# A change to a kernel

A Trainium2 kernel in Tile for eight cores. Each change is traced through the code before it is run; then its result is given, and at the end why.

## The reference

~~~python
import numpy as np
import jax
import jax.numpy as jnp
def _softmax(x, axis=-1):
    return jax.nn.softmax(x, axis=axis)
def _gelu(x):
    return jax.nn.gelu(x, approximate=True)
def _silu(x):
    return jax.nn.silu(x)
def _sigmoid(x):
    return jax.nn.sigmoid(x)
def _layernorm(x, axis=-1, eps=1e-05):
    m = jnp.mean(x, axis=axis, keepdims=True)
    v = jnp.var(x, axis=axis, keepdims=True)
    return (x - m) / jnp.sqrt(v + eps)
def _scatter_add(tgt, idx, src, axis=0):
    return tgt.at[idx].add(src)
def _segment_sum(src, seg, n):
    return jax.ops.segment_sum(src, seg, n)
kernel_name = 'mk_metaformer_d1_conv_nchw512_r4_9f839a'
def setup_float32(seed: int=0):
    np.random.seed(seed)
    _w = jnp.asarray
    def _rec_inputs():
        import jax
        import jax.numpy as jnp
        _gk = jax.random.key(0)
        x = -0.0003957 + 1 * jax.random.normal(jax.random.fold_in(_gk, 1), (8, 128, 56, 56), jnp.float32)
        return x
    x = _rec_inputs()
    def _L0_conv_setup():
        import jax, jax.numpy as jnp
        import numpy as np
        KSZ = 7
        HEADS = 16
        DIM = 128
        key = jax.random.key(0)
        k0, k1, k2, k3 = jax.random.split(key, 4)
        B, C, H, W = (8, DIM, 56, 56)
        x = jax.random.normal(k0, (B, C, H, W), jnp.float32)
        qkv_w = jax.random.normal(k1, (3 * C, C), jnp.float32) * 0.02
        rpb = jax.random.normal(k2, (HEADS, 2 * KSZ - 1, 2 * KSZ - 1), jnp.float32) * 0.02
        proj_w = jax.random.normal(k3, (C, C), jnp.float32) * 0.02
        proj_b = jnp.zeros((C,), jnp.float32)
        return {'x': x, 'qkv_w': qkv_w, 'rpb': rpb, 'proj_w': proj_w, 'proj_b': proj_b}
    _L0_conv_all = _L0_conv_setup()
    _L0_conv_in = {k: v for k, v in _L0_conv_all.items() if k in ('qkv_w', 'rpb', 'proj_w', 'proj_b')}
    del _L0_conv_all
    def _L0_ffn_setup():
        import jax, jax.numpy as jnp
        import numpy as np
        TOP_K = 2
        key = jax.random.key(0)
        ks = jax.random.split(key, 6)
        B, T, C, E, H = (4, 1024, 128, 8, 512)
        x = jax.random.normal(ks[0], (B, T, C), dtype=jnp.float32)
        W_router = jax.random.normal(ks[1], (C, E), dtype=jnp.float32) * 0.02
        W1 = jax.random.normal(ks[2], (E, C, H), dtype=jnp.float32) * 0.02
        b1 = jnp.zeros((E, H), dtype=jnp.float32)
        W2 = jax.random.normal(ks[3], (E, H, C), dtype=jnp.float32) * 0.02
        b2 = jnp.zeros((E, C), dtype=jnp.float32)
        return {'x': x, 'W_router': W_router, 'W1': W1, 'b1': b1, 'W2': W2, 'b2': b2}
    _L0_ffn_all = _L0_ffn_setup()
    _L0_ffn_in = {k: v for k, v in _L0_ffn_all.items() if k in ('W_router', 'W1', 'b1', 'W2', 'b2')}
    del _L0_ffn_all
    return {'x': x, 'L0_conv_qkv_w': _L0_conv_in['qkv_w'], 'L0_conv_rpb': _L0_conv_in['rpb'], 'L0_conv_proj_w': _L0_conv_in['proj_w'], 'L0_conv_proj_b': _L0_conv_in['proj_b'], 'L0_ffn_W_router': _L0_ffn_in['W_router'], 'L0_ffn_W1': _L0_ffn_in['W1'], 'L0_ffn_b1': _L0_ffn_in['b1'], 'L0_ffn_W2': _L0_ffn_in['W2'], 'L0_ffn_b2': _L0_ffn_in['b2']}
def reference_float32(x, L0_conv_qkv_w, L0_conv_rpb, L0_conv_proj_w, L0_conv_proj_b, L0_ffn_W_router, L0_ffn_W1, L0_ffn_b1, L0_ffn_W2, L0_ffn_b2):
    import jax
    import jax.numpy as jnp
    def _L0_conv_ref(x, qkv_w, rpb, proj_w, proj_b):
        import jax, jax.numpy as jnp
        import numpy as np
        KSZ = 7
        HEADS = 16
        DIM = 128
        B, C, H, W = x.shape
        h, d = (HEADS, C // HEADS)
        scale = d ** (-0.5)
        r = KSZ // 2
        xf = x.transpose(0, 2, 3, 1)
        qkv = (xf @ qkv_w.T).reshape(B, H, W, 3, h, d).transpose(3, 0, 4, 1, 2, 5)
        q, k, v = (qkv[0] * scale, qkv[1], qkv[2])
        si = jnp.clip(jnp.arange(H) - r, 0, H - KSZ)
        sj = jnp.clip(jnp.arange(W) - r, 0, W - KSZ)
        ii = jnp.arange(H)
        jj = jnp.arange(W)
        logits = []
        for a in range(KSZ):
            ka = jnp.take(k, si + a, axis=2)
            bias_i = rpb[:, si + a - ii + (KSZ - 1)]
            for c in range(KSZ):
                kac = jnp.take(ka, sj + c, axis=3)
                bj = sj + c - jj + (KSZ - 1)
                l = jnp.einsum('bhijd,bhijd->bhij', q, kac) + bias_i[:, :, bj][None]
                logits.append(l)
        logits = jnp.stack(logits, axis=-1)
        attn = jax.nn.softmax(logits, axis=-1)
        out = jnp.zeros_like(q)
        t = 0
        for a in range(KSZ):
            va = jnp.take(v, si + a, axis=2)
            for c in range(KSZ):
                vac = jnp.take(va, sj + c, axis=3)
                out = out + attn[..., t, None] * vac
                t += 1
        out = out.transpose(0, 2, 3, 1, 4).reshape(B, H, W, C)
        y = out @ proj_w.T + proj_b
        return y.transpose(0, 3, 1, 2)
    def _L0_ffn_ref(x, W_router, W1, b1, W2, b2):
        import jax, jax.numpy as jnp
        import numpy as np
        TOP_K = 2
        B, T, C = x.shape
        E = W_router.shape[1]
        x_flat = x.reshape(B * T, C)
        logits = x_flat @ W_router
        probs = jax.nn.softmax(logits, axis=-1)
        topk_p, topk_i = jax.lax.top_k(probs, TOP_K)
        topk_p = topk_p / topk_p.sum(axis=-1, keepdims=True)
        combine = (jax.nn.one_hot(topk_i, E, dtype=x_flat.dtype) * topk_p[..., None]).sum(axis=1)
        out = jnp.zeros_like(x_flat)
        for e in range(E):
            h = jax.nn.relu(x_flat @ W1[e] + b1[e])
            y = h @ W2[e] + b2[e]
            out = out + combine[:, e:e + 1] * y
        return out.reshape(B, T, C)
    def _gn(v, G=32, eps=1e-05):
        B_, C_, H_, W_ = v.shape
        g = v.reshape(B_, G, C_ // G, H_, W_)
        m = jnp.mean(g, axis=(2, 3, 4), keepdims=True)
        s = jnp.var(g, axis=(2, 3, 4), keepdims=True)
        return ((g - m) / jnp.sqrt(s + eps)).reshape(v.shape)
    def _ln_c(v, eps=1e-06):
        m = jnp.mean(v, axis=1, keepdims=True)
        s = jnp.var(v, axis=1, keepdims=True)
        return (v - m) / jnp.sqrt(s + eps)
    def _ln_t(v, eps=1e-05):
        m = jnp.mean(v, axis=-1, keepdims=True)
        s = jnp.var(v, axis=-1, keepdims=True)
        return (v - m) / jnp.sqrt(s + eps)
    def _to_tokens(v):
        B_, C_, H_, W_ = v.shape
        return v.reshape(B_, C_, H_ * W_).transpose(0, 2, 1)
    def _from_tokens(t, like):
        B_, C_, H_, W_ = like.shape
        return t.transpose(0, 2, 1).reshape(B_, C_, H_, W_)
    x = x + _L0_conv_ref(_ln_c(x), L0_conv_qkv_w, L0_conv_rpb, L0_conv_proj_w, L0_conv_proj_b)
    t = _to_tokens(x)
    t = t + _L0_ffn_ref(_ln_t(t), L0_ffn_W_router, L0_ffn_W1, L0_ffn_b1, L0_ffn_W2, L0_ffn_b2)
    x = _from_tokens(t, x)
    return x
_drawn_inputs = setup_float32
def setup_float32(seed=0):
    import zlib
    import numpy as np
    out = dict(_drawn_inputs(seed))
    spreads = {'L0_conv_proj_b': (0.0, 0.1), 'L0_ffn_b1': (0.0, 0.376), 'L0_ffn_b2': (0.0, 0.1)}
    factors = {'L0_conv_qkv_w': 5.569, 'L0_conv_rpb': 8.0, 'L0_conv_proj_w': 5.564}
    for name, (base, spread) in spreads.items():
        noise = np.random.default_rng([zlib.crc32(name.encode()), seed]).standard_normal(out[name].shape)
        drawn = base * np.exp(spread * noise) if base else spread * noise
        out[name] = jnp.asarray(drawn.astype(out[name].dtype))
    for name, factor in factors.items():
        out[name] = (out[name] * factor).astype(out[name].dtype)
    return out
def setup_inputs():
    return {k: jnp.asarray(v).astype(jnp.bfloat16) for k, v in setup_float32(0).items()}
def reference(**inputs):
    out = reference_float32(**{k: v.astype(jnp.float32) for k, v in inputs.items()})
    return jax.tree.map(lambda v: v.astype(jnp.bfloat16), out)
~~~

## The kernel

This version passes the check below.

~~~python
import contextlib
import numpy as np
import ml_dtypes
from concourse import mybir
import concourse.bass as bass
from collections import deque
BF = mybir.dt.bfloat16
F32 = mybir.dt.float32
AF = mybir.ActivationFunctionType
ALU = mybir.AluOpType
AX = mybir.AxisListType
STARTS = [5 * i for i in range(10)]
QR = [(0, 8)] + [(5 * i + 3, 5 * i + 8) for i in range(1, 9)] + [(48, 56)]
QW = [(0, 8), (3, 8), (3, 11)]
def ctype(i):
    return 0 if i == 0 else (2 if i == 9 else 1)
def input_shard_spec():
    return {"x": (("core_a", "core_b", "hbm"), None, None, None)}
KCOLS = {}
def consts(nc):
    parts = []
    def put(name, m):
        m = m.reshape(128, -1)
        off = sum(p.shape[1] for p in parts)
        KCOLS[name] = (off, m.shape[1])
        parts.append(m.astype(np.float32))
    put("ident", np.eye(128))
    put("cen", np.eye(128) - 1.0 / 128)
    put("ones", np.full((128, 1), 1.0 / 128))
    e4 = np.zeros((128, 4, 32))
    for h in range(4):
        e4[:, h, 8 * h:8 * h + 8] = 1
    put("e4", e4)
    drop = np.eye(128)
    drop[127, :] = -1
    drop[:, 127] = 0
    put("drop", drop)
    mk = np.zeros((11, 11, 11, 11))
    for q in range(11):
        s = min(max(q - 3, 0), 4)
        for r in range(11):
            t = min(max(r - 3, 0), 4)
            mk[s:s + 7, t:t + 7, q, r] = 1
    put("mk", np.concatenate([mk.reshape(121, 121), np.zeros((7, 121))], 0))
    b16 = np.zeros((128, 16))
    b16[np.arange(128), np.arange(128) // 8] = 1
    put("b16", b16)
    put("one1", np.ones((128, 128)))
    big = np.concatenate(parts, 1)
    f = np.zeros((128, 20), np.float32)
    for p in range(128):
        f[p, (p % 32) // 8] = 8 ** -0.5
    f[:, 8] = 1e-6
    f[:, 9] = 1e-5
    f[:127, 10] = 1
    f[127, 11] = 1
    f[:, 12:20] = 8 - np.arange(8)
    return nc.inline_tensor(big.astype(ml_dtypes.bfloat16), "k_big"), nc.inline_tensor(f, "k_f")
SEC_MID = [[0, 1, 2], [3, 4, 5, 6], [7, 8, 9]]
NRM_MID = [2, 1]
SEC_EDGE = [[0, 1], [2, 3, 4], [5, 6, 7], [8, 9]]
NRM_EDGE = [2, 2]
GUARD = 32.0
def runs(sec):
    out = []
    for b in sec:
        if out and ctype(out[-1][0]) == ctype(b):
            out[-1].append(b)
        else:
            out.append([b])
    return out
def width(b):
    return QR[b][1] - QR[b][0]
def kernel(tc, ins, outs):
    nc = tc.nc
    x_d, wqkv_d, rpb_d = ins["x"], ins["L0_conv_qkv_w"], ins["L0_conv_rpb"]
    wp_d, pb_d = ins["L0_conv_proj_w"], ins["L0_conv_proj_b"]
    wr_d, w1_d, b1_d = ins["L0_ffn_W_router"], ins["L0_ffn_W1"], ins["L0_ffn_b1"]
    w2_d, b2_d = ins["L0_ffn_W2"], ins["L0_ffn_b2"]
    out_d = outs[0]
    kbig, kf_d = consts(nc)
    NCH, CH = 7, 448
    stk = contextlib.ExitStack()
    with stk:
        per = stk.enter_context(tc.sbuf_pool(name="per", bufs=1))
        wk = stk.enter_context(tc.sbuf_pool(name="wk", bufs=2))
        evp = stk.enter_context(tc.sbuf_pool(name="ev", bufs=3))
        wk1 = stk.enter_context(tc.sbuf_pool(name="wk1", bufs=1))
        ptp = stk.enter_context(tc.sbuf_pool(name="pt", bufs=4))
        bigp = stk.enter_context(tc.psum_pool(name="big", bufs=2))
        odp = stk.enter_context(tc.psum_pool(name="od", bufs=1))
        pyp = stk.enter_context(tc.psum_pool(name="py", bufs=1))
        msp = stk.enter_context(tc.psum_pool(name="ms", bufs=2))
        nc.scalar.preload_act_table_set("natural_log_exp_and_others")
        xb = per.tile([128, 3136], BF, name="xb")
        xv = x_d[0].rearrange("c h w -> c (h w)")
        kb = per.tile([128, kbig.shape[1]], BF, name="kb")
        kf = per.tile([128, 20], F32, name="kf")
        wraw = per.tile([128, 4, 128], BF, name="wraw")
        PADF, PADB, RW = 128, 192, 2776
        rscr = nc.dram_tensor("rpb_scr", [1, PADF + 2704 + PADB], BF)
        nc.sync.dma_start(out=rscr[:, PADF:PADF + 2704], in_=rpb_d[:, :, :].rearrange("(o h) a b -> o (h a b)", o=1))
        zpad = per.tile([1, PADB], BF, name="zpad")
        nc.vector.memset(zpad[:], 0.0)
        nc.scalar.dma_start(out=rscr[:, 0:PADF], in_=zpad[:, 0:PADF])
        nc.scalar.dma_start(out=rscr[:, PADF + 2704:], in_=zpad[:])
        nc.sync.dma_start(out=xb[:, 0:896], in_=xv[:, 0:896])
        nc.scalar.dma_start(out=kb[:], in_=kbig[:, :])
        nc.sync.dma_start(out=wraw[:, 0:3, :], in_=wqkv_d[:, :].rearrange("(t o) i -> o t i", t=3))
        nc.scalar.dma_start(out=wraw[:, 3, :], in_=wp_d[:, :])
        rpt = per.tile([16, 169], BF, name="rpt")
        nc.sync.dma_start(out=rpt[:], in_=rpb_d[:, :, :].rearrange("h a b -> h (a b)"))
        nc.scalar.dma_start(out=kf[:], in_=kf_d[:, :])
        pb = per.tile([128, 1], BF, name="pb")
        with nc.allow_non_contiguous_dma("small"):
            nc.sync.dma_start(out=pb[:], in_=pb_d[:].rearrange("(p o) -> p o", o=1))
        pbf = per.tile([128, 1], F32, name="pbf")
        nc.gpsimd.tensor_copy(pbf[:], pb[:])
        rsh = per.tile([128, RW], BF, name="rsh")
        for ky in range(11):
            src = rscr[:, PADF - 72 + 13 * ky:PADF - 72 + 13 * ky + RW]
            src = bass.AP(tensor=src.tensor, offset=src.offset, ap=[[1, 11], [1, RW]])
            (nc.sync, nc.scalar)[ky % 2].dma_start(out=rsh[11 * ky:11 * ky + 11, :], in_=src)
        nc.sync.dma_start(out=xb[:, 896:1792], in_=xv[:, 896:1792])
        nc.sync.dma_start(out=xb[:, 1792:3136], in_=xv[:, 1792:3136])
        def K(name):
            o, n = KCOLS[name]
            return kb[:, o:o + n]
        ident, cen, ones, drop, b16, one1 = K("ident"), K("cen"), K("ones"), K("drop"), K("b16"), K("one1")
        e4 = K("e4").rearrange("p (h c) -> p h c", h=4)
        mk = K("mk")
        w1 = per.tile([128, 8, 512], BF, name="w1")
        w127 = [evp.tile([128, 8, CH], BF, name="ev")[:].rearrange("p a b -> p (a b)")[:, 0:2048].rearrange("p (e h) -> p e h", e=4) for _ in range(2)]
        w2 = per.tile([128, 8, 4, 128], BF, name="w2")
        nc.sync.dma_start(out=w1[:], in_=w1_d[:, :, :].rearrange("e c h -> c e h"))
        s = w1_d[0, 127:128, :]
        for k in range(2):
            nc.sync.dma_start(out=w127[k], in_=bass.AP(tensor=s.tensor, offset=s.offset + k * 4 * 128 * 512, ap=[[0, 128], [128 * 512, 4], [1, 512]]))
        for e in range(8):
            nc.sync.dma_start(out=w2[:, e], in_=w2_d[e].rearrange("(t p) c -> p t c", p=128))
        b2 = per.tile([8, 128], BF, name="b2")
        nc.sync.dma_start(out=b2[:], in_=b2_d[:, :])
        wrr = per.tile([128, 8], BF, name="wrr")
        nc.sync.dma_start(out=wrr[:], in_=wr_d[:, :])
        vps = [per.tile([128, 10, 4, 128], BF, name=f"vp{i}") for i in range(2)]
        for v in vps:
            nc.gpsimd.memset(v[:], 0.0)
        wT = per.tile([128, 4, 128], BF, name="wT")
        wm = wk.tile([128, 3, 1], F32, name="wm")
        wc = wk.tile([128, 4, 128], BF, name="wc")
        nc.vector.tensor_reduce(wm[:], wraw[:, 0:3, :], axis=AX.X, op=ALU.add)
        nc.vector.tensor_scalar(wm[:], wm[:], -1.0 / 128, None, op0=ALU.mult)
        nc.vector.tensor_tensor(wc[:, 0:3], wraw[:, 0:3, :], wm[:].to_broadcast([128, 3, 128]), op=ALU.add)
        nc.vector.tensor_copy(wc[:, 3, :].rearrange("p (j h d) -> p h j d", h=4, j=4), wraw[:, 3, :].rearrange("p (h j d) -> p h j d", h=4, j=4))
        tp = msp.tile([128, 4, 128], BF, name="ms")
        for t in range(4):
            nc.tensor.transpose(tp[:, t], wc[:, t, :], ident)
        nc.scalar.copy(wT[:], tp[:])
        def rstd_a(src, c0, n):
            T = 4 * n
            s = slice(c0 * CH, (c0 + n) * CH)
            sq = wk1.tile([128, 2 * CH], BF, name="sq")
            nc.vector.tensor_mul(sq[:, 0:n * CH], src[:, s], src[:, s])
            st = msp.tile([128, T, 2], F32, name="ms")
            for t in range(T):
                u = c0 * CH + 112 * t
                nc.tensor.matmul(st[0:112, t, 0:1], src[:, u:u + 112], ones, start=True, stop=True)
                nc.tensor.matmul(st[0:112, t, 1:2], sq[:, 112 * t:112 * t + 112], ones, start=True, stop=True)
            return st
        def rstd_b(st, n, ei):
            T = 4 * n
            P = slice(0, 112)
            sv = wk.tile([128, 12, 2], F32, name="sv")
            v = wk.tile([128, 12], F32, name="var")
            rs = wk.tile([128, 12], F32, name="rs")
            hi = wk.tile([128, 2, 12], BF, name="hi")
            nc.vector.tensor_copy(sv[P, 0:T], st[P])
            nc.vector.tensor_mul(v[P, 0:T], sv[P, 0:T, 0], sv[P, 0:T, 0])
            nc.vector.tensor_sub(v[P, 0:T], sv[P, 0:T, 1], v[P, 0:T])
            nc.vector.tensor_scalar(v[P, 0:T], v[P, 0:T], 0.0, None, op0=ALU.max)
            nc.scalar.activation(v[P, 0:T], v[P, 0:T], AF.Ln, bias=kf[P, 8 + ei:9 + ei])
            nc.scalar.activation(rs[P, 0:T], v[P, 0:T], AF.Exp, scale=-0.5)
            nc.vector.tensor_copy(hi[P, 0, 0:T], rs[P, 0:T])
            nc.vector.tensor_sub(hi[P, 1, 0:T], rs[P, 0:T], hi[P, 0, 0:T])
            return hi
        def rstd_c(hi, src, dst, c, cl):
            rb = msp.tile([128, CH], F32, name="ms")
            for t in range(4):
                for k in range(2):
                    nc.tensor.matmul(rb[:, 112 * t:112 * t + 112], hi[0:112, k, 4 * cl + t:4 * cl + t + 1].to_broadcast([112, 128]),
                                     ident[0:112, 0:112], start=k == 0, stop=k == 1)
            nc.vector.tensor_mul(dst, src[:, c * CH:c * CH + CH], rb[:])
        x1 = per.tile([128, 3136], BF, name="x1")
        kts = per.tile([128, 10, 616], BF, name="kts")
        xns = per.tile([128, 10, 616], BF, name="xns")
        qbd = per.tile([128, 4, 3136], BF, name="qbd")
        rmx = [per.tile([128, 2], F32, name=f"rmx{i}") for i in range(4)]
        safe = [per.tile([128, 1], F32, name=f"safe{i}") for i in range(4)]
        fl = [per.tile([1, 1], F32, name=f"fl{i}") for i in range(4)]
        rok = per.tile([1, 1], F32, name="rok")
        GR = [(0, 2), (2, 2), (4, 2), (6, 1)]
        def pre_qk(c, sqs, cl, xn):
            s = slice(c * CH, c * CH + CH)
            xs = slice(cl * CH, cl * CH + CH)
            ps = bigp.tile([128, 2, 512], F32, name="big")
            for t in range(2):
                nc.tensor.matmul(ps[:, t, 0:CH], wT[:, t, :], xn[:, xs], start=True, stop=True)
            qt = wk.tile([128, CH], BF, name="qt")
            nc.scalar.copy(qt[:], ps[:, 0, 0:CH])
            a = xn[:, cl * CH:cl * CH + 1]
            src = bass.AP(tensor=a.tensor, offset=a.offset, ap=[list(a.ap[0]), [5, 10], [56, 8], [1, 11]])
            nc.vector.tensor_copy(xns[:, :, 88 * c:88 * c + 88].rearrange("p b (r x) -> p b r x", r=8), src)
            a = ps[:, 1, 0:1]
            src = bass.AP(tensor=a.tensor, offset=a.offset, ap=[list(a.ap[0]), [5, 10], [56, 8], [1, 11]])
            nc.scalar.copy(kts[:, :, 88 * c:88 * c + 88].rearrange("p b (r x) -> p b r x", r=8), src)
            for h in range(4):
                nc.vector.tensor_scalar(qbd[:, h, s], qt[:], kf[:, h:h + 1], None, op0=ALU.mult)
            nc.scalar.activation(sqs[:, 1, cl * CH:cl * CH + CH], ps[:, 1, 0:CH], AF.Square)
            nc.gpsimd.tensor_mul(sqs[:, 0, cl * CH:cl * CH + CH], qt[:], qt[:])
        def guard(g, sqs):
            n = GR[g][1]
            P = slice(0, 112)
            nm = msp.tile([128, 2, 8, 16], F32, name="ms")
            for t in range(4 * n):
                for k in range(2):
                    nc.tensor.matmul(nm[P, k, t, :], sqs[:, k, 112 * t:112 * t + 112], b16, start=True, stop=True)
            nc.vector.tensor_reduce(rmx[g][P], nm[P, :, 0:4 * n, :].rearrange("p k t h -> p k (t h)"), axis=AX.X, op=ALU.max)
            if g:
                nc.vector.tensor_max(rmx[g][P], rmx[g][P], rmx[g - 1][P])
            rb = wk.tile([128, 2], BF, name="rmb")
            nc.vector.tensor_copy(rb[P], rmx[g][P])
            tr = msp.tile([1, 2, 112], F32, name="ms")
            for k in range(2):
                nc.tensor.matmul(tr[:, k, :], rb[P, k:k + 1], ident[P, 0:112], start=True, stop=True)
            m2 = wk.tile([1, 2], F32, name="gm2")
            nc.vector.tensor_reduce(m2[:], tr[:], axis=AX.X, op=ALU.max)
            pr = wk.tile([1, 1], F32, name="gpr")
            nc.vector.tensor_mul(pr[:], m2[:, 0:1], m2[:, 1:2])
            nc.vector.tensor_scalar(fl[g][:], pr[:], 8.0 * GUARD * GUARD, rok[:, 0:1], op0=ALU.is_le, op1=ALU.mult)
            fb = wk.tile([1, 1], BF, name="gfb")
            nc.vector.tensor_copy(fb[:], fl[g][:])
            bc = msp.tile([128, 1], F32, name="ms")
            nc.tensor.matmul(bc[:], one1[0:1, :], fb[:], start=True, stop=True)
            nc.vector.tensor_copy(safe[g][:], bc[:])
        def bias_guard():
            rm = wk.tile([16, 1], F32, name="rm")
            nc.vector.tensor_reduce(rm[:], rpt[:], axis=AX.X, op=ALU.max, apply_absolute_value=True)
            rb = wk.tile([16, 1], BF, name="rmb2")
            nc.vector.tensor_copy(rb[:], rm[:])
            tr = msp.tile([1, 16], F32, name="ms")
            nc.tensor.matmul(tr[:], rb[:], ident[0:16, 0:16], start=True, stop=True)
            nc.vector.tensor_reduce(rok[:], tr[:], axis=AX.X, op=ALU.max)
            nc.vector.tensor_scalar(rok[:], rok[:], 8.0, None, op0=ALU.is_le)
        tabs = {}
        for a in range(3):
            for b in range(3):
                tabs[a, b] = per.tile([128, 16, (QW[a][1] - QW[a][0]) * (QW[b][1] - QW[b][0])], BF, name=f"tab{a}{b}")
        def table(a, b, eng):
            (y0, y1), (x0, x1_) = QW[a], QW[b]
            ny, nx = y1 - y0, x1_ - x0
            base = 72 + (6 - y0) * 13 + (6 - x0)
            s = rsh[0:121, base:base + 1]
            src = bass.AP(tensor=s.tensor, offset=s.offset, ap=[list(s.ap[0]), [169, 16], [-13, ny], [-1, nx]])
            m = mk[0:121, 11 * y0 + x0:11 * y0 + x0 + 1]
            m = bass.AP(tensor=m.tensor, offset=m.offset, ap=[list(m.ap[0]), [0, 16], [11, ny], [1, nx]])
            eng.tensor_mul(tabs[a, b][0:121].rearrange("p h (y x) -> p h y x", y=ny), src, m)
        aux, faux = deque(), deque()
        done = set()
        def add(fn, tag=None, q=aux):
            q.append((fn, tag))
        def pump(q=aux, n=1):
            for _ in range(n):
                if q:
                    fn, tag = q.popleft()
                    fn()
                    done.add(tag)
        def require(tag):
            while tag not in done:
                pump()
        def add_pre(g):
            c0, n = GR[g]
            S = {}
            def a():
                S["st"] = rstd_a(xb, c0, n)
            def b():
                S["hi"] = rstd_b(S["st"], n, 0)
                S["xn"] = wk.tile([128, 2 * CH], BF, name="xn")
                S["sqs"] = wk.tile([128, 2, 2 * CH], BF, name="sqs")
            add(a)
            add(b)
            for c in range(c0, c0 + n):
                add(lambda c=c: rstd_c(S["hi"], xb, S["xn"][:, (c - c0) * CH:(c - c0) * CH + CH], c, c - c0))
            for c in range(c0, c0 + n):
                add(lambda c=c: pre_qk(c, S["sqs"], c - c0, S["xn"]))
            add(lambda: guard(g, S["sqs"]), ("pre", g))
        qb4 = qbd[:].rearrange("p h (r c) -> p h r c", r=56)
        cur = {}
        def vproj(br, i0, n):
            r0 = STARTS[br]
            vp = vps[br % 2]
            ps = msp.tile([128, 4, 128], F32, name="ms")
            for i in range(n):
                nc.tensor.matmul(ps[0:121, i, :], xns[:, i0 + i, 11 * r0:11 * r0 + 121], wT[:, 2, :], start=True, stop=True)
            o = vp[0:121, i0, 0, 0:8]
            o = bass.AP(tensor=o.tensor, offset=o.offset, ap=[list(o.ap[0]), [512, n], [136, 4], [32, 4], [1, 8]])
            (nc.scalar.copy if i0 == 4 else nc.vector.tensor_copy)(o, ps[0:121, 0:n, :].rearrange("p i (h j d) -> p i h j d", h=4, j=4))
        def add_v(br):
            for i0, n in ((0, 4), (4, 4), (8, 2)):
                add(lambda i0=i0, n=n: vproj(br, i0, n), ("v", br) if i0 == 8 else None)
        def qk(br, sec, pr):
            r0, (qa, qb_) = STARTS[br], QR[br]
            nr = qb_ - qa
            lg = bigp.tile([128, 2, 512], F32, name="big")
            o = 0
            for b in sec:
                n, ca = 4 * nr * width(b), QR[b][0]
                for ti in range(2):
                    t = 32 * (2 * pr + ti)
                    nc.tensor.matmul(lg[0:121, ti, o:o + n], kts[t:t + 32, b, 11 * r0:11 * r0 + 121],
                                     qb4[t:t + 32, :, qa:qb_, ca:ca + width(b)], start=True, stop=True, tile_position=(t, 0))
                o += n
            P = ptp.tile([128, 2, 512], BF, name="P")
            g = (r0 + 10) // 16
            nc.scalar.activation(P[0:121, :, 0:o], lg[0:121, :, 0:o], AF.Exp, scale=safe[g][0:121, 0:1])
            o = 0
            for rn in runs(sec):
                nb, n = len(rn), 4 * nr * width(rn[0])
                pv = P[0:121, :, o:o + nb * n].rearrange("p t (i c) -> p t i c", i=nb)
                tb = tabs[ctype(br), ctype(rn[0])][0:121, 8 * pr:8 * pr + 8, :]
                nc.vector.tensor_mul(pv, pv, tb.rearrange("p (t o h) q -> p t o (h q)", t=2, o=1).to_broadcast([121, 2, nb, n]))
                o += nb * n
            return P
        def av(br, sec, pr, P, OD, off, last):
            nr = QR[br][1] - QR[br][0]
            vp = vps[br % 2]
            o, oo = 0, off
            for b in sec:
                nq = nr * width(b)
                for ti in range(2):
                    hl = 2 * pr + ti
                    for j in range(4):
                        nc.tensor.matmul(OD[32 * j:32 * j + 32, 0, oo:oo + nq], vp[0:121, b, hl, 32 * j:32 * j + 32],
                                         P[0:121, ti, o + j * nq:o + j * nq + nq], start=oo == 0 and hl == 0, stop=False, tile_position=(0, 32 * j))
                o += 4 * nq
                oo += nq
            o, oo = 0, off
            rs = runs(sec)
            for rn in rs:
                nb, nq = len(rn), nr * width(rn[0])
                for ti in range(2):
                    hl = 2 * pr + ti
                    pv = P[0:121, ti, o:o + nb * 4 * nq].rearrange("p (b j q) -> p b j q", b=nb, j=4)
                    for j in range(4):
                        nc.tensor.matmul(OD[32 * j:32 * j + 32, 1, oo:oo + nb * nq].rearrange("p (b q) -> p b q", b=nb), e4[0:121, hl, :],
                                         pv[:, :, j, :], start=False, stop=last and rn is rs[-1] and ti == 1, tile_position=(0, 32 * j))
                o += nb * 4 * nq
                oo += nb * nq
            return oo
        def norm(br, blks, OD, N):
            qa, qb_ = QR[br]
            nr = qb_ - qa
            rd = wk.tile([128, 224], F32, name="rd")
            nc.scalar.activation(rd[:, 0:N], OD[:, 1, 0:N], AF.Ln)
            nc.scalar.activation(rd[:, 0:N], rd[:, 0:N], AF.Exp, scale=-1.0)
            at = wk.tile([128, 224], BF, name="at")
            off, u0 = 0, 0
            for rn in runs(blks):
                k, w = len(rn), width(rn[0])
                ov = at[:, 0:N].rearrange("p (y x) -> p y x", y=nr)[:, :, u0:u0 + k * w].rearrange("p y (k x) -> p k y x", k=k)
                sl = slice(off, off + nr * k * w)
                nc.vector.tensor_mul(ov, OD[:, 0, sl].rearrange("p (k y x) -> p k y x", k=k, y=nr),
                                     rd[:, sl].rearrange("p (k y x) -> p k y x", k=k, y=nr))
                off, u0 = sl.stop, u0 + k * w
            x0 = QR[blks[0]][0]
            def fin():
                pr = msp.tile([128, 224], F32, name="ms")
                nc.tensor.matmul(pr[:, 0:N], wT[:, 3, :], at[:, 0:N], start=True, stop=True)
                def img(t):
                    return t[:].rearrange("p (r c) -> p r c", r=56)[:, qa:qb_, x0:x0 + u0]
                nc.vector.scalar_tensor_tensor(img(x1), pr[:, 0:N].rearrange("p (y x) -> p y x", y=nr), pbf[:, 0:1],
                                               img(xb), op0=ALU.add, op1=ALU.add)
            return fin
        units = []
        for br in range(10):
            edge = br in (0, 9)
            secs, nrm = (SEC_EDGE, NRM_EDGE) if edge else (SEC_MID, NRM_MID)
            i = 0
            for k in nrm:
                blks = sum(secs[i:i + k], [])
                for m in range(k):
                    for pr in range(2):
                        units.append((br, secs[i + m], pr, m == 0 and pr == 0, m == k - 1 and pr == 1, blks))
                i += k
        wr = per.tile([128, 8], BF, name="wr")
        cscr = nc.dram_tensor("c_scr", [NCH, 8, CH], BF)
        ffnq = deque()
        def wprep():
            ps = msp.tile([128, 8], F32, name="ms")
            nc.tensor.matmul(ps[:], drop, wrr[:], start=True, stop=True)
            nc.vector.tensor_copy(wr[:], ps[:])
        def top2(rl, cb):
            P = slice(0, 112)
            B = [112, 4, 8]
            l, k1, k2, l2 = [wk.tile([128, 4, 8], F32, name=n) for n in ("l", "k1", "k2", "l2")]
            m1, m2, mm, d, c1 = [wk.tile([128, 4, 1], F32, name=n) for n in ("m1", "m2", "mm", "d", "c1")]
            pri = kf[P, 12:20].rearrange("p (o e) -> p o e", o=1).to_broadcast(B)
            def first(k, v, m):
                nc.vector.tensor_reduce(m[P], v[P], axis=AX.X, op=ALU.max)
                nc.vector.tensor_tensor(k[P], v[P], m[P].to_broadcast(B), op=ALU.is_equal)
                nc.vector.tensor_mul(k[P], k[P], pri)
                nc.vector.tensor_reduce(mm[P], k[P], axis=AX.X, op=ALU.max)
                nc.vector.tensor_tensor(k[P], k[P], mm[P].to_broadcast(B), op=ALU.is_equal)
            nc.vector.tensor_copy(l[P], rl[P])
            first(k1, l, m1)
            nc.vector.scalar_tensor_tensor(l2[P], k1[P], -1e30, l[P], op0=ALU.mult, op1=ALU.add)
            first(k2, l2, m2)
            nc.vector.tensor_sub(d[P], m2[P], m1[P])
            nc.scalar.activation(d[P], d[P], AF.Exp)
            nc.vector.tensor_scalar(c1[P], d[P], 1.0, None, op0=ALU.add)
            nc.vector.reciprocal(c1[P], c1[P])
            nc.vector.tensor_mul(d[P], d[P], c1[P])
            nc.vector.tensor_mul(k1[P], k1[P], c1[P].to_broadcast(B))
            nc.vector.tensor_mul(k2[P], k2[P], d[P].to_broadcast(B))
            nc.vector.tensor_add(cb[P], k1[P], k2[P])
        def add_ffn(c):
            S = {}
            s = slice(c * CH, c * CH + CH)
            def p1():
                S["st"] = rstd_a(x1, c, 1)
            def p2():
                S["hi"] = rstd_b(S["st"], 1, 1)
            def p3():
                S["xr"] = wk.tile([128, CH], BF, name="xr")
                rstd_c(S["hi"], x1, S["xr"][:], c, 0)
            def p4():
                ps = msp.tile([128, CH], F32, name="ms")
                nc.tensor.matmul(ps[:], cen, S["xr"][:], start=True, stop=True)
                S["xl"] = wk.tile([128, CH], BF, name="xl")
                nc.scalar.activation(S["xl"][:], ps[:], AF.Identity, scale=kf[:, 10:11], bias=kf[:, 11:12])
            def p5():
                rl = msp.tile([128, 4, 8], F32, name="ms")
                for t in range(4):
                    nc.tensor.matmul(rl[0:112, t, :], S["xl"][:, 112 * t:112 * t + 112], wr[:], start=True, stop=True)
                S["cb"] = wk.tile([128, 4, 8], BF, name="cb")
                top2(rl, S["cb"])
            def p6():
                tp = msp.tile([8, CH], BF, name="ms")
                for t in range(4):
                    nc.tensor.transpose(tp[:, 112 * t:112 * t + 112], S["cb"][0:112, t, :], ident[0:112, 0:112])
                S["cT"] = wk.tile([8, CH], BF, name="cT")
                nc.vector.tensor_copy(S["cT"][:], tp[:])
                nc.sync.dma_start(out=cscr[c], in_=S["cT"][:])
                S["ce"] = wk1.tile([128, 8, CH], BF, name="ce")
                S["xe"] = wk.tile([128, 8, CH], BF, name="xe")
                a = cscr[c, 0:1, :]
                for h in range(2):
                    nc.sync.dma_start(out=S["ce"][:, 4 * h:4 * h + 4], in_=bass.AP(tensor=a.tensor, offset=a.offset + 4 * h * CH, ap=[[0, 128], [CH, 4], [1, CH]]))
            for p in (p1, p2, p3, p4, p5, p6):
                add(p, None, faux)
            def mkxe(e):
                nc.gpsimd.tensor_mul(S["xe"][:, e:e + 2], S["xl"][:].rearrange("p (o n) -> p o n", o=1).to_broadcast([128, 2, CH]), S["ce"][:, e:e + 2])
            def ready():
                for e in range(0, 8, 2):
                    mkxe(e)
            add(ready, None, faux)
            for _ in range(3):
                add(lambda: None, None, faux)
            add(lambda: None, ("ffn", c), faux)
            class Step:
                def __init__(self, e):
                    self.e = e
                def f1a(self):
                    e = self.e
                    ph = bigp.tile([128, 2, 512], F32, name="big")
                    for t in range(2):
                        nc.tensor.matmul(ph[:, t, 0:CH], w1[:, e, 128 * t:128 * t + 128], S["xe"][:, e], start=True, stop=True)
                    self.h0 = wk.tile([128, 2, CH], BF, name="h0")
                    nc.scalar.activation(self.h0[:], ph[:, :, 0:CH], AF.Relu)
                def f1b(self):
                    e = self.e
                    self.h1 = wk.tile([128, 2, CH], BF, name="h1")
                    for t in range(2):
                        ph = msp.tile([128, CH], F32, name="ms")
                        nc.tensor.matmul(ph[:], w1[:, e, 256 + 128 * t:384 + 128 * t], S["xe"][:, e], start=True, stop=True)
                        nc.vector.tensor_scalar(self.h1[:, t], ph[:], 0.0, None, op0=ALU.max)
                def f2a(self):
                    e = self.e
                    if e == 0:
                        S["py"] = pyp.tile([128, CH], F32, name="py")
                        nc.tensor.matmul(S["py"][:], b2[:], S["cT"][:], start=True, stop=False)
                    for t in range(2):
                        nc.tensor.matmul(S["py"][:], w2[:, e, t, :], self.h0[:, t], start=False, stop=False)
                def f2b(self):
                    e = self.e
                    for t in range(2):
                        nc.tensor.matmul(S["py"][:], w2[:, e, 2 + t, :], self.h1[:, t], start=False, stop=e == 7 and t == 1)
                    if e == 7:
                        mine = wk.tile([128, CH], BF, name="mine")
                        nc.vector.tensor_add(mine[:], S["py"][:], x1[:, s])
                        send(c, mine)
            for e in range(8):
                ffnq.append((("ffn", c), Step(e)))
        def send(c, mine):
            s = slice(c * CH, c * CH + CH)
            ev = evp.tile([128, 8, CH], BF, name="ev")
            e_ = ev[:]
            with tc.collective(replica_groups=[list(range(8))], shared_outs=[e_], sems=1) as cc:
                (recv,) = cc.sems
                cc.remote_dma_broadcast_einops(e_, mine[:], remote_sem=recv, repeat="R p f -> S p R f")
                cc.wait_inc(recv, 16, acquire=[e_])
            nc.sync.dma_start(out=out_d.rearrange("r c h w -> c r (h w)")[:, :, s], in_=e_)
        add_pre(0)
        pump(n=2)
        bias_guard()
        pump(n=len(aux))
        nc.vector.tensor_scalar(rsh[0:121], rsh[0:121], 8.0, -8.0, op0=ALU.min, op1=ALU.max)
        nc.scalar.activation(rsh[0:121], rsh[0:121], AF.Exp)
        for b in range(3):
            table(0, b, nc.vector)
        for b in (0, 1, 2):
            table(1, b, nc.gpsimd)
        for e in range(8):
            nc.gpsimd.tensor_sub(w1[:, e], w1[:, e], w127[e // 4][:, e % 4])
        nc.sync.dma_start(out=w1[127:128, :, :].rearrange("p e h -> p (e h)"), in_=b1_d[:, :].rearrange("(o e) h -> o (e h)", o=1))
        for b in range(3):
            table(2, b, nc.gpsimd)
        add_v(0)
        add_pre(1)
        add_v(1)
        add(wprep, "wprep")
        add_pre(2)
        add_pre(3)
        OD = {"t": None, "off": 0}
        pend_a = deque()
        pend_f = None
        fins = deque()
        ui, nch = 0, 0
        def av_unit(u, P):
            nonlocal nch
            br, sec, pr, first, last, blks = u
            require(("v", br))
            if first:
                OD["t"], OD["off"] = odp.tile([128, 2, 256], F32, name="OD"), 0
            end = av(br, sec, pr, P, OD["t"], OD["off"], last)
            if pr == 1:
                OD["off"] = end
            return last
        while ui < len(units) or pend_a or ffnq or pend_f or faux:
            if ui < len(units):
                u = units[ui]
                ui += 1
                br = u[0]
                require(("pre", (STARTS[br] + 10) // 16))
                if u[3] and u[1][0] == 0 and 1 <= br < 9:
                    add_v(br + 1)
                pend_a.append((u, qk(u[0], u[1], u[2])))
                ready_a = len(pend_a) > 2
            else:
                ready_a = bool(pend_a)
            nxt_f = None
            if ffnq and ffnq[0][0] in done:
                nxt_f = ffnq.popleft()[1]
                nxt_f.f1a()
            fins_now, fins = fins, deque()
            if ready_a:
                u, P = pend_a.popleft()
                if av_unit(u, P):
                    br = u[0]
                    f = norm(br, u[5], OD["t"], OD["off"])
                    fins.append((f, br, u[5][-1] == 9))
            if pend_f:
                pend_f.f2a()
            if nxt_f:
                nxt_f.f1b()
            if pend_f:
                pend_f.f2b()
            for f, br, endrow in fins_now:
                f()
                if endrow:
                    if br == 0:
                        require("wprep")
                    while nch < NCH and (nch + 1) * 8 <= QR[br][1]:
                        add_ffn(nch)
                        nch += 1
            pend_f = nxt_f
            pump()
            pump(faux)
~~~

## The check

Each version is built for the chip and then run in the instruction-level simulator with its race detector on. The run must end, and the outputs must be finite and agree with the reference within bounds. A version can fail by a data race, a semaphore race, a deadlock, NaN or inf, wrong values, a read of memory that it has not written, or a refusal by the build. The simulator fills memory that was never written with NaN and refuses most reads of bytes that still belong to an earlier tile. Tile gives a tile its slot at its first write; tiles of one tag take their slots in the order in which the code first writes them, while other ready work may be reordered; a deadlock over slots is found when the kernel is built.

## Change 1, to the kernel above

~~~diff
--- before.py
+++ after.py
@@ -458,13 +458,12 @@
             for p in (p1, p2, p3, p4, p5, p6):
                 add(p, None, faux)
             def mkxe(e):
-                nc.gpsimd.tensor_mul(S["xe"][:, e:e + 2], S["xl"][:].rearrange("p (o n) -> p o n", o=1).to_broadcast([128, 2, CH]), S["ce"][:, e:e + 2])
+                (nc.gpsimd if e else nc.vector).tensor_mul(S["xe"][:, e:e + 2], S["xl"][:].rearrange("p (o n) -> p o n", o=1).to_broadcast([128, 2, CH]), S["ce"][:, e:e + 2])
             def ready():
                 for e in range(0, 8, 2):
                     mkxe(e)
             add(ready, None, faux)
-            for _ in range(3):
-                add(lambda: None, None, faux)
+            add(lambda: None, None, faux)
             add(lambda: None, ("ffn", c), faux)
             class Step:
                 def __init__(self, e):
@@ -583,5 +582,5 @@
                         add_ffn(nch)
                         nch += 1
             pend_f = nxt_f
-            pump()
+            pump(n=2)
             pump(faux)
~~~

### Trace

1. The diff by hunk.
- `mkxe(0)` moves from gpsimd to vector. It touches `xe[:, 0:2]` (bufs 2), `xl` and `ce` (bufs 1).
- The three empty `faux` entries between `ready` and the `("ffn", c)` tag become one. This shifts when `f1a` may start.
- The final `pump()` of `aux` becomes `pump(n=2)`. It touches `vps`, `xns`, `kts`, `qbd` and tag `ms` through the queued closures.

2. `mkxe(0)` on vector: all three operands are bf16 in SBUF, starting at partition 0, two inputs and one output of [128, 2, 448]. The Trainium skill's hang rule for Vector instructions concerns two SBUF inputs that start in different quadrants; here both start in quadrant 0. `ce` is filled by the two DMAs in `p6`, one entry earlier, and Tile tracks that write. Halves e=0,1 (vector) and e=2..7 (gpsimd) are disjoint, so the operand check closes.

3. Fewer delays: can `xe` slots run out or be read early? Each chunk now has 9 `faux` entries. If `ready` comes at iteration T, the tag is done at T+2 and steps run T+3..T+10. The next chunk's `ready` comes at T+9 at the earliest and the one after at T+18, past the last `f1b` of chunk c at T+10. Two slots suffice. `f1a` is still traced after `ready`, so the data dependence stands. For `ce`, the next `p6` is at T+8, after the reads at T.

4. `pump(n=2)` and the `ms` slots: could two `st` tiles hold both slots while another `ms` tile is wanted? Numbering the initial queue: v0 is 1–3, pre1 4–10, v1 11–13, wprep 14, pre2 15–21, pre3 22–26. Iteration k pumps 2k+1 and 2k+2. Iteration 10 pumps 21 (guard) and 22 (pre3 `a`, an `st`), and `add_ffn(0)` has just run, so `p1` takes a second `st`. Both slots are held. In iteration 11 `fins_now` is empty and `ffnq` has no ready step, so the next `ms` user is item 24, after item 23 (`rstd_b`) has read the first `st`. No cycle here.

5. `pump(n=2)` and `vps`: does `vproj` for br+1 overwrite a buffer that row br-1 still reads? `vps[br % 2]` is shared by br+1 and br-1. `add_v(br + 1)` is called at the first unit of br, while `ready_a = len(pend_a) > 2` makes `av` lag `qk` by two units. At the first unit f of br, `av` handles f-2; unit f-1, the last of br-1, is handled in iteration f+1.

6. With one pump, iteration f writes blocks 0–3 only (`i0=0, n=4`), and blocks 4–7 are written at the end of f+1, after `av(f-1)`. The last middle section is `[7, 8, 9]`, so the old order held. With two pumps and an empty queue, iteration f also emits `vproj(br, 4, 4)`, which writes blocks 4–7, before `av(f-1)`.

7. Is the queue empty then? Rows start at units 0, 8, 14, 20, 26 and so on.
- br=1, f=8: v2 queues as items 27–29, behind others, written from iteration 13. Row 0 ended at iteration 9; safe.
- br=2, f=14: 28 items pumped, one left. Iteration 14 pumps v2(8,2) and v3(0,4) only; v3(4,4) follows at 15, after `av(13)`. Safe.
- br=3, f=20: the queue emptied at iteration 15. Iteration 20 pumps v4(0,4) and v4(4,4) into `vps[0]`. Iteration 21 then runs `av(19)`: row 2, section `[7, 8, 9]`, pr=1, reading `vp[0:121, 7, 2:4, ...]`, which now holds row 4's values.

The same repeats for br=4..8.

8. Does anything stop it? `require(("v", br))` only ensures that the write has been made, not that old reads are over. Tile orders by traced order, so it makes `av(19)` wait for the new write: no race, no NaN, simply another row's V. Denominators come from `e4` and `P` and stay right.

9. Size: rows 2..7, block 7, heads with hl 2 and 3, which is half of the 16 heads, over 6 × 25 = 150 of 3136 pixels. The V window lies ten image rows away, so it is unrelated data; projected by the enlarged `proj_w`, the error is of the size of the attention output itself.

10. Weighing: the operand move, the delays and the `ms` slots close. The overwrite of `vps` block 7 is fixed by traced order and happens on every schedule. The forecast is finite but wrong outputs in about five percent of pixels.

Verdict before the run: it gives wrong values (chance of passing: 5 in 100).

### Result

The version gave wrong values.

~~~text
AssertionError: relative error 1.073677e-01 > 2e-2
assert 0.10736771898880236 < 0.02
~~~

## Trying a fix

Steps 6 to 8 found it: `vproj(br, 4, 4)` overwrites block 7 before `av(f-1)` reads it, matching the finite error 1.073677e-01 against 2e-2. The repair must queue the next V one unit later; this keeps `pump(n=2)` and needs no third `vps` buffer.

~~~diff
--- before.py
+++ after.py
@@ -551,5 +551,5 @@
                 br = u[0]
                 require(("pre", (STARTS[br] + 10) // 16))
-                if u[3] and u[1][0] == 0 and 1 <= br < 9:
+                if u[2] == 1 and u[1][0] == 0 and 1 <= br < 9:
                     add_v(br + 1)
                 pend_a.append((u, qk(u[0], u[1], u[2])))
~~~

The new condition holds once per middle row, at unit f+1. That iteration runs `av(f-1)` before its final pump, so all old reads precede the new writes. Once the queue is empty, `("v", br + 1)` is done at f+2, ahead of its first use at f+8. Each `vproj` takes an `ms` tile and releases it after one copy, so the shifted interleaving should build. A fault hidden behind the wrong values is the remaining risk, a small one. Chance of passing: 92 in 100.

The patched version passed the check.

The run confirms that the rows' values agree once the V projections are queued at unit f+1; it was not run on a chip. This cures the fault with all three hunks kept, though none was tested alone. From row 4's V on, it gives up one unit of lead for every block, 0–3 included, which had been safe. The margin still rests on the two-unit lag of `ready_a`. One label in the try's cause is false: "`vproj(br, 4, 4)`" is `vproj(br + 1, 4, 4)`.

## Why change 1 failed

Tile keeps the order in which the code traces conflicting accesses, and `vps[br % 2]` is a buffer that the code reuses by hand; a read traced after a new write returns the new write, ordered, finite and wrong. The rule comes from the code and Tile. Before the change the single `pump()` protected these lines: with the queue empty at f, blocks 4–7 were emitted only at the end of iteration f+1, after that iteration's `av`. A chip would read the wrong row's V too, since the order is fixed.

The trace in hindsight. The forecast was right. Step 7 decided it, on the two-unit lag of step 5 and the two-pump order of step 6. Recounted: 26 initial items, 28 pumped before iteration 14, the queue empty after iteration 15, blocks 4–7 of row 4 written in iteration 20, read for row 2 in iteration 21; rows 2 to 7, 6 × 25 = 150 of 3136 pixels. A label in step 6 is false: the call that overwrites blocks 4–7 writes row br+1, so it is `vproj(br + 1, 4, 4)`; with br it would write the other buffer. Step 7 names the rows rightly. Step 9's error size was an estimate; the result gives only an overall error. Step 4 tested one place where two `st` tiles meet; the failing version built and ran to the comparison, and the patched version, which keeps `pump(n=2)`, passed, so no slot deadlock arose. The patched version also keeps the vector `mkxe(0)` and the shorter delay, so steps 2 and 3 agree with its pass.

To carry over. When more queued closures are emitted per iteration, check for each manually reused buffer, such as `vps[br % 2]`, that the overwriting closure is still traced after the last lagging read; Tile faithfully orders the conflicting accesses as the code traces them, even when it is the wrong row.
